# A change to a kernel

A Trainium2 kernel in raw Bass. Each change is traced through the code before it is run; then its result is given, and at the end why.

## The inputs

The reference program's inputs, by name, type and shape:

~~~text
x: float32 [16, 512, 512]
ctx_1024: float32 [16, 77, 512]
L0_xattn_pe: float32 [1024, 128]
L0_xattn_W_in: float32 [512, 512]
L0_xattn_b_in: float32 [512]
L0_xattn_g_ln: float32 [512]
L0_xattn_beta_ln: float32 [512]
L0_xattn_Wp1: float32 [128, 640]
L0_xattn_bp1: float32 [640]
L0_xattn_Wp2: float32 [640, 512]
L0_xattn_bp2: float32 [512]
L0_xattn_a: float32 [1]
L0_xattn_g1: float32 [512]
L0_xattn_be1: float32 [512]
L0_xattn_W1a: float32 [512, 1024]
L0_xattn_b1a: float32 [1024]
L0_xattn_W1b: float32 [1024, 512]
L0_xattn_b1b: float32 [512]
L0_xattn_g2: float32 [512]
L0_xattn_be2: float32 [512]
L0_xattn_W2a: float32 [512, 1024]
L0_xattn_b2a: float32 [1024]
L0_xattn_W2b: float32 [1024, 512]
L0_xattn_b2b: float32 [512]
L0_ffn_w_router: float32 [512]
L0_ffn_W1: float32 [512, 2048]
L0_ffn_b1: float32 [2048]
L0_ffn_W2: float32 [2048, 512]
L0_ffn_b2: float32 [512]
~~~

## The kernel

This version passes the check below. Parts that the changes do not touch are left out, as marked.

~~~python
import math
from collections import namedtuple
from contextlib import ExitStack
import concourse.bass as bass
from concourse import mybir
ALU = mybir.AluOpType
ACT = mybir.ActivationFunctionType
F32 = mybir.dt.float32
F32R = mybir.dt.float32r
I32 = mybir.dt.int32
U32 = mybir.dt.uint32
P = 128
EPS = 1e-5
D = 512
KC = D // P
NB, S = 16, 512
NT = S // P
F = 1024
NF = F // P
FM = 2048
NFM = FM // P
# ... lines 22 to 34 left out
GROWS = 2 * (EDGES[-1] + P) + PAD
DH = D // 2
ZPH = [len(range(ph, CTX, 2)) for ph in range(2)]
RW = D + 2
HALF = 64
RP = 6
ZPAD = -(-ZROWS // 64) * 64
Stage = namedtuple("Stage", "sync gpsimd scalar vector tensor")
CONSTANTS = (-0.5, EPS, 0.0)
class LayerNorm:
    def __init__(self, nc, sb, sem, name, const):
        self.nc, self.const = nc, const
# ... lines 47 to 56 left out
        self.shift = sb(name + "_shift", [P, NT])
# ... lines 58 to 66 left out
    def pool(self, pool, n, shift=False):
        pool.wait_ge(self.s_mv, NT * n + NT)
        self.nc.gpsimd.tensor_tensor(self.veps[:, :], self.mv[:, :, 1], self.const[:, 1, :],
                                     ALU.add).then_inc(self.s_veps, 1)
# ... lines 71 to 73 left out
        if shift:
# ... lines 75 to 78 left out
            self.nc.gpsimd.tensor_tensor(self.shift[:, :], self.const[:, 2, :], self.prod[:, :],
                                         ALU.subtract).then_inc(self.s_shift, 1)
class DoubleLayerNorm:
    def __init__(self, nc, sb, sem, name, const):
# ... lines 83 to 88 left out
        self.shift = sb(name + "_shift", [P, 2, NT])
# ... lines 90 to 103 left out
    def pool(self, pool, n):
        pool.wait_ge(self.s_mv, NT * n + NT)
        self.nc.gpsimd.tensor_tensor(self.veps[:, 0, :], self.mv[:, :, 1], self.const[:, 1, :], ALU.add)\
            .then_inc(self.s_veps, 1)
        self.nc.gpsimd.tensor_scalar(self.veps[:, 1, :], self.mv[:, :, 1], 1.0 + EPS, EPS * EPS, ALU.mult, ALU.add)\
# ... lines 109 to 117 left out
        for k in range(2):
            pool.wait_ge(self.s_prod, 2 * n + 1 + k)
            self.nc.gpsimd.tensor_tensor(self.shift[:, k, :], self.const[:, 2, :], self.prod[:, k, :],
# ... lines 121 to 123 left out
class Halves:
    def __init__(self, nc, sem, name, src, hi, lo, raw, scale=None, parts=1):
# ... lines 126 to 129 left out
        self.s_lo = sem(f"{name}_split")
# ... lines 131 to 138 left out
    def split_hi(self, act, k):
        self.loaded(act, k)
        scale = {} if self.scale is None else {"scale": self.scale[:, k:k + 1]}
        self.nc.scalar.activation(self.hi[:, k], self.raw[:, k], ACT.Copy, **scale).then_inc(self.s_hi, 1)
    def split_lo(self, dve, k, nth=None, on=None):
        dve.wait_ge(self.s_hi, (k if nth is None else nth) + 1)
        hi = self.hi[:, k].bitcast(F32)
        if self.scale is None:
            op = (on or self.nc.vector).tensor_tensor(self.lo[:, k], self.raw[:, k], hi, ALU.subtract)
        else:
            op = self.nc.vector.scalar_tensor_tensor(self.lo[:, k], self.raw[:, k], self.scale[:, k:k + 1],
                                                     hi, ALU.mult, ALU.subtract)
        op.then_inc(self.s_lo, 1)
def bias_chunk(pe, out, raw, beta, k):
    for h in range(2):
        last = pe.matmul(out[h][0:1, :], beta[:, k:k + 1], raw[:, h * 512:(h + 1) * 512],
                         start=(k == 0), stop=(k == KC - 1), skip_group_check=True)
# ... lines 156 to 158 left out
def product(pe, out, terms, last=True):
# ... lines 160 to 163 left out
class Room:
    def __init__(self, nc, at, end):
        self.nc, self.at, self.end = nc, at, end
    def take(self, name, shape, dt=F32, line=32):
        at = -(-self.at // line) * line
        self.at = at + math.prod(shape[1:]) * 4
        assert self.at <= self.end, (name, self.at, self.end)
        return self.nc.alloc_sbuf_tensor_at(name, shape, dt, offset=at)
def cut3(flat, at, k, n):
    return flat[:, at:at + k * n].rearrange("p (k n) -> p k n", k=k)
LINE = 256
# ... lines 175 to 191 left out
def setup(nc, T, weights, spectra, tables, fz, s_fz, b1, zhi, zlo, gpad, const, s_g2, X0, s_x0,
          b_cols, s_bcols, ln0, b_b1, s_b_b1, ident, s_id, s_const):
    with ExitStack() as ctx:
# ... lines 195 to 203 left out
        ct = [h[:, :, 0:ZROWS] for h in weights.halves(0, KC, ZPAD)]
        win = weights.halves(2 * KC * ZPAD, KC, D)
# ... lines 206 to 217 left out
        m_ct = Halves(nc, sem, "context", T["ctxT"], *ct, parts=KC)
# ... lines 219 to 222 left out
        m_w1 = Halves(nc, sem, "w1a", T["W1a"], *w1, scale=g1c, parts=2)
        m_w2 = Halves(nc, sem, "w1b", T["W1b"], *w2, parts=4)
# ... lines 225 to 227 left out
        s_w2a = [sem(f"w2a_loaded{k}") for k in range(KC)]
# ... lines 229 to 255 left out
        s_cols = sem("columns_loaded")
# ... lines 257 to 285 left out
        def _(sp):
            m_wp1.load(sp)
            m_pet.load(sp)
            sp.dma_start(ident, T["ident"]).then_inc(s_id, 16)
# ... lines 290 to 304 left out
            sp.dma_start(g1c[:, :], T["g1"]).then_inc(s_cols, 16)
            sp.dma_start(be1c[:, :], T["be1"]).then_inc(s_cols, 16)
            sp.dma_start(b1c[:, :], T["b1a"]).then_inc(s_cols, 16)
# ... lines 308 to 373 left out
        def _(act):
# ... lines 375 to 380 left out
            def hidden(n):
                f, m = HID[n]
                act.wait_ge(s_hid, n + 1)
                nc.scalar.activation(ps[n % R][:, :], ps[n % R][:, :], ACT.Silu,
                                     bias=bp1[:, f:f + 1]).then_inc(s_silu, 1)
# ... lines 386 to 430 left out
            act.wait_ge(s_cols, 48)
# ... lines 432 to 452 left out
        def _(dve):
# ... lines 454 to 487 left out
            def z_affine(n):
# ... lines 489 to 492 left out
                nc.vector.scalar_tensor_tensor(at, at, rstd[0:r, k:k + 1], vec["beta_ln"][0:r, :],
                                               ALU.mult, ALU.add).then_inc(s_n, 1)
# ... lines 495 to 537 left out
            def copy_bias(c, banks):
                dve.wait_ge(s_b, KC * c + KC)
# ... lines 540 to 544 left out
            for k in range(KC):
                dve.wait_ge(s_b, KC + k + 1)
# ... lines 547 to 550 left out
            nc.vector.tensor_tensor(b_b1[:, :], bps[0][:, 0:NF], b_cols[2][:, :], ALU.add).then_inc(s_b_b1, 1)
# ... lines 552 to 554 left out
            nc.vector.tensor_tensor(b1[:, :], zps[0][:, 0:NF], b1c[:, :], ALU.add).then_inc(s_bout, 1)
        @block.tensor
        def _(pe):
# ... lines 558 to 600 left out
            pe.wait_ge(m_wp1.s_lo, 1)
            pe.wait_ge(m_pet.s_lo, 1)
            for n in range(NH - 2):
                hidden(n)
            pe.wait_ge(m_wp2.s_lo, KH)
# ... lines 606 to 610 left out
            pe.wait_ge(m_win.s_lo, KC)
            pe.wait_ge(m_ct.s_lo, KC)
            pe.wait_ge(m_dft.s_lo, 1)
# ... lines 614 to 627 left out
            pe.wait_ge(s_cols, 48)
            for k in range(KC):
                m_w1.loaded(pe, k)
                bias_chunk(pe, zps, m_w1.raw[:, k], be1c, k).then_inc(s_b, 1)
            bias_to_column(0, bps[0])
            bias_to_column(1, zps[0])
class FfnRoom:
    def __init__(self, nc, ctx, sem, room):
# ... lines 636 to 648 left out
        self.s_t = sem("transposed")
        self.s_thi = sem("transposed_hi_done")
        self.s_xT = sem("input_ready")
class Ffn:
    def __init__(self, nc, room, nf, func, w1, w2, b1, units_before, tiles_before, turned_before=0):
        self.turned_before = turned_before
        self.nc, self.nf, self.func, self.w1, self.w2, self.b1 = nc, nf, func, w1, w2, b1
        self.xT, self.hid, self.acc, self.up, self.side = room.xT, room.hid, room.acc, room.up, room.side
        self.s_up, self.s_act, self.s_hi, self.s_hid, self.s_down = room.s_up, room.s_act, room.s_hi, room.s_hid, room.s_down
        self.s_acc, self.s_sum, self.s_hat, self.s_t, self.s_thi, self.s_xT = \
# ... lines 659 to 666 left out
    def turned(self, u):
        return NT * (self.turned_before + u)
# ... lines 669 to 706 left out
    def transpose(self, pe, src, ident, t):
        for k in range(KC):
            last = pe.transpose(self.side[t % 2][:, k * P:(k + 1) * P], src[:, k * P:(k + 1) * P], ident)
        last.then_inc(self.s_t, 1)
    def activate(self, act, u, f):
        self.activate_up(act, u, f)
        self.hidden_hi(act, u, f)
    def activate_up(self, act, u, f):
        act.wait_ge(self.s_up, self.tiles(u) + f + 1)
        self.nc.scalar.activation(self.up[f % 2][:, :], self.up[f % 2][:, :], self.func,
                                  bias=self.b1[:, f:f + 1]).then_inc(self.s_act, 1)
# ... lines 718 to 722 left out
    def input_hi(self, act, u, t):
        act.wait_ge(self.s_t, self.turned(u) + t + 1)
        side = self.side[t % 2][:, :].rearrange("p (k n) -> p k n", k=KC)
        self.nc.scalar.activation(self.xT[0][:, :, t * P:(t + 1) * P], side, ACT.Copy).then_inc(self.s_thi, 1)
    def hidden_lo(self, dve, u, f):
        dve.wait_ge(self.s_hi, self.tiles(u) + f + 1)
        self.nc.vector.tensor_tensor(self.hid[1][:, f % 2, :], self.up[f % 2][:, :],
                                     self.hid[0][:, f % 2, :].bitcast(F32), ALU.subtract)\
            .then_inc(self.s_hid, 1)
# ... lines 732 to 742 left out
class Turned:
    def __init__(self, nc, sem, name, ffn, src, blocks, moved):
        self.nc, self.ffn, self.src, self.blocks, self.moved = nc, ffn, src, blocks, moved
# ... lines 746 to 756 left out
    def move(self, sp):
        blocks = self.blocks.rearrange("p (k j n) -> p k j n", k=KC, j=4)
        for i in range(NT):
            for j in range(4):
                sp.dma_start(self.moved[32 * j:32 * j + 32, :, i * P:(i + 1) * P],
                             blocks[32 * i:32 * i + 32, :, j, :]).then_inc(self.s_moved, 16)
    def input_hi(self, act, k):
        self.nc.scalar.activation(self.ffn.xT[0][:, k, :], self.moved[:, k, :], ACT.Copy).then_inc(self.ffn.s_thi, 1)
    def input_lo(self, dve, u, k):
        dve.wait_ge(self.ffn.s_thi, self.ffn.rows(u) + k + 1)
        self.nc.vector.tensor_tensor(self.ffn.xT[1][:, k, :], self.moved[:, k, :], self.ffn.xT[0][:, k, :].bitcast(F32),
# ... lines 768 to 770 left out
    for par in range(2):
        body(par, 0, par, par == 0, False)
    with eng.Fori(1, n - 1) as i:
        for par in range(2):
            body(2 * i + par, i, par, False, False)
    for par in range(2):
# ... lines 777 to 779 left out
def ffn_weights(weights):
    return weights.halves(0, KC, F), weights.halves(2 * KC * F, NF, D)
def stage_a_tables(tables):
    return tables.halves(0, 1, 4 * P)
def stage_a(nc, sem, room, T, weights, spectra, tables, fz, s_fz, ffn, hat, s_g2, X0, s_x0, X1, s_ys, zhi, zlo, y_dram,
            ident, next_w1, s_y0, ln0, next_ln):
    inv = stage_a_tables(tables)
    G = filter_spectra(spectra)
    X = [X0, X1]
    SLOTS = 4
    pr = [room.take(f"a_pr{h}", [P, SLOTS, D], F32R, LINE) for h in "hl"]
    zn = room.take("a_zn", [P, 2, D], F32R, LINE)
    b2 = room.take("a_b2", [P, D])
    zs = room.take("a_zs", [P, 4, D])
    ta = [room.take(f"a_ta{n}", [P, D]) for n in range(2)]
    tb = [room.take(f"a_tb{n}", [P, D]) for n in range(2)]
    conv = room.take("a_conv", [P, 2, D])
# ... lines 797 to 799 left out
    s_x = [[sem(f"x_loaded{p}_{h}") for h in range(2)] for p in range(2)]
# ... lines 801 to 811 left out
    s_r = sem("ffn_output_done")
# ... lines 813 to 820 left out
    def sync(sp):
# ... lines 822 to 828 left out
        def store_y(b, par, h):
            sp.dma_start(one(y_rows, b, h), X[par][:, half[h], :]).then_inc(s_ys[par], 16)
        def load_x(b, i, par, first, h):
            if not first:
                sp.wait_ge(s_ys[1 - par], 32 * (i + par) - 16 + 16 * h)
            sp.dma_start(X[1 - par][:, half[h], :], one(x_rows, b + 1, h)).then_inc(s_x[1 - par][h], 16)
        def body(b, i, par, first, last):
# ... lines 836 to 844 left out
            if last:
                sp.wait_ge(s_ys[0], 32 * (NB // 2))
                sp.dma_start(X[0][:, :, :], y_dram.rearrange("b (t p) d -> b p t d", p=P)[0]).then_inc(s_y0, 16)
                sp.wait_ge(s_pc, STEPS * NP * b + STEPS * 3 + MULT_AT[3])
                next_w1.load(sp)
# ... lines 850 to 853 left out
    def rest_sync(sp):
        for h in range(2):
            sp.wait_ge(s_y, NT * (NB - 1) + 2 * h + 2)
            sp.dma_start(one(y_rows, NB - 1, h), X[1][:, half[h], :]).then_inc(s_ys[1], 16)
    def gpsimd(pool):
        def add_bias(n, par):
            for t in range(NT):
                pool.wait_ge(s_xn, NT * n + t + 1)
                nc.gpsimd.tensor_tensor(X[par][:, t, :], X[par][:, t, :], b2[:, :], ALU.add).then_inc(s_xb, 1)
        pool.wait_ge(s_vec, 16)
        add_bias(0, 0)
        def body(b, i, par, first, last):
            if last:
                next_ln.pool(pool, 0, shift=True)
            else:
                ln0.pool(pool, b + 1)
                add_bias(b + 1, 1 - par)
        batches_loop(pool, body)
    def scalar(act):
        def next_hat_tile(t):
# ... lines 874 to 876 left out
            if t >= 2:
                act.wait_ge(ffn.s_t, NT * NB + t - 1)
            nc.scalar.activation(hat[:, t % 2, :], X[0][:, t, :], ACT.Identity, bias=next_ln.shift[:, t:t + 1],
                                 scale=next_ln.rstd[:, t:t + 1]).then_inc(s_hat, 1)
        def hat_tile(n, par, t):
            if t == 0:
                act.wait_ge(ln0.s_shift, 2 * n + 2)
            if t >= 2:
                act.wait_ge(ffn.s_t, NT * n + t - 1)
            nc.scalar.activation(hat[:, t % 2, :], X[par][:, t, :], ACT.Identity, bias=ln0.shift[:, 1, t:t + 1],
                                 scale=ln0.rstd[:, 1, t:t + 1]).then_inc(s_hat, 1)
        def normalise(n, par, t):
            nc.scalar.activation(X[par][:, t, :], X[par][:, t, :], ACT.Identity, bias=ln0.shift[:, 0, t:t + 1],
                                 scale=ln0.rstd[:, 0, t:t + 1]).then_inc(s_xn, 1)
        def z_copy(b, n, first=False):
# ... lines 892 to 907 left out
        hat_tile(0, 0, 0)
        hat_tile(0, 0, 1)
        ffn.input_hi(act, 0, 0)
        ffn.input_hi(act, 0, 1)
        hat_tile(0, 0, 2)
        hat_tile(0, 0, 3)
# ... lines 914 to 919 left out
        def body(b, i, par, first, last):
            for f in range(NF):
                ffn.activate_up(act, b, f)
# ... lines 923 to 928 stand in the diff
                    z_copy(b, 3, first)
                if f in (2, 3, 4, 6):
                    product_hi(b, par, (2, 3, 4, 6).index(f), first)
                if f == 6 and last:
                    next_hat_tile(0)
                    next_hat_tile(1)
                if f == 6 and not last:
# ... lines 936 to 949 stand in the diff
                product_hi(b, par, 4, first)
# ... lines 951 to 957 stand in the diff
                z_copy(b + 1, 0)
                z_copy(b + 1, 1)
            product_hi(b, par, 5, first)
# ... lines 961 to 968 left out
    def output(dve, b, par, t):
        dve.wait_ge(s_xb, NT * b + t + 1)
        ffn.output_summed(dve, b, t)
        nc.vector.tensor_tensor(X[par][:, t, :], ffn.acc[t][:, :], X[par][:, t, :], ALU.add).then_inc(s_r, 1)
    def y(dve, b, par, t):
# ... lines 974 to 979 left out
        nc.vector.tensor_tensor(X[par][:, t, :], by, X[par][:, t, :], ALU.mult).then_inc(s_y, 1)
    def outputs(dve, b, par):
        for t in range(NT):
            output(dve, b, par, t)
        dve.wait_ge(s_r, NT * b + NT)
# ... lines 985 to 988 left out
    def vector(dve):
        def part(b, par, k, first):
# ... lines 991 to 1001 left out
            def add(term):
                nc.vector.tensor_tensor(acc, acc, term, ALU.add).then_inc(s_pc, 1)
# ... lines 1004 to 1010 left out
            if j == 1:
# ... lines 1012 to 1015 left out
                add(t0)
                if p >= 1:
                    product_lo(dve, b, par, p - 1)
            if j == 2:
                dve.wait_ge(s_pc, done + 4)
                multiply(3, t0)
                add(t1)
            if j == 3:
                dve.wait_ge(s_pc, done + 6)
                add(t0)
# ... lines 1026 to 1028 left out
        def body(b, i, par, first, last):
            for f in range(NF):
                ffn.hidden_lo(dve, b, f)
                if f == 1 and not first:
                    y(dve, b - 1, 1 - par, 2)
# ... lines 1034 to 1045 stand in the diff
                    dve.wait_ge(s_y0, 16)
                    next_ln.dve(dve, X[0], 0)
                if f in (3, 4) and not last:
# ... lines 1049 to 1054 stand in the diff
                outputs(dve, b, par)
        batches_loop(dve, body)
    def rest_outputs(dve):
# ... lines 1058 to 1069 left out
    def tensor(pe):
# ... lines 1071 to 1080 left out
        def transpose(n, t):
            pe.wait_ge(s_hat, NT * n + t + 1)
            ffn.transpose(pe, hat[:, t % 2, :], ident, t)
# ... lines 1084 to 1089 left out
        def body(b, i, par, first, last):
            for f in range(NF):
# ... lines 1092 to 1110 left out
            ffn.down_product(pe, b, NF - 2)
# ... lines 1112 to 1114 left out
            ffn.down_product(pe, b, NF - 1)
# ... lines 1116 to 1121 left out
    return Stage(sync, gpsimd, scalar, vector, tensor), (rest_sync, rest_outputs, rest_y, rest_inverse), (s_pc, STEPS * NP * NB, s_y)
class Ranking:
    def __init__(self, nc, large, sb, sem, scratch, const, ident):
        self.nc, self.ident = nc, ident
        self.x1, self.us = (large(n, [P, NT, D]) for n in ("x1", "u"))
# ... lines 1127 to 1131 left out
        self.sc, self.rk = sb("scores", [P, NT]), sb("ranks", [P, NT])
# ... lines 1133 to 1140 left out
        self.s_x1 = sem("x1_done")
# ... lines 1142 to 1154 left out
    def normalise(self, act, n, first=False):
# ... lines 1156 to 1158 left out
        for t in range(NT):
            self.nc.scalar.activation(self.xm[:, t, :], self.x1[:, t, :], ACT.Identity,
                                      bias=self.ln.shift[:, t:t + 1], scale=self.ln.rstd[:, t:t + 1])\
                .then_inc(self.s_xm, 1)
    def x1_stats(self, dve, n):
        dve.wait_ge(self.s_x1, NT * n + NT)
        self.ln.dve(dve, self.x1, n)
    def scores(self, dve, n, tiles):
        for t in tiles:
            dve.wait_ge(self.s_xm, NT * n + t + 1)
            self.nc.vector.tensor_tensor_reduce(self.junk, self.xm[:, t, :], self.wr, 1.0, 0.0, ALU.mult, ALU.add,
# ... lines 1170 to 1173 left out
    def count(self, dve, n, t, spread):
        if t == 0:
            dve.wait_ge(self.s_st, n + 1)
        self.nc.vector.tensor_scalar(self.junk, spread, self.sc[:, t:t + 1], None, ALU.is_gt, ALU.add,
# ... lines 1178 to 1184 left out
    def ranks(self, dve, n):
        v, at = self.nc.vector, bass.ds(n * NT, NT)
        v.tensor_tensor(self.rk[:, :], self.cnt[:, 0, :], self.cnt[:, 1, :], ALU.add).then_inc(self.s_rk, 1)
        dve.wait_ge(self.s_rk, n + 1)
        v.tensor_tensor(self.row[:, :], self.rk[:, :], self.base[:, at], ALU.add).then_inc(self.s_row, 1)
# ... lines 1190 to 1192 left out
    def post(self, pool, n, first=False):
        if not first:
            pool.wait_ge(self.s_us, 16 * n)
        for t in range(NT):
            pool.wait_ge(self.s_xm, NT * n + t + 1)
            self.nc.gpsimd.tensor_tensor(self.us[:, t, :], self.x1[:, t, :], self.xm[:, t, :], ALU.add)\
# ... lines 1199 to 1204 left out
    def scatter(self, pool, n, xs_dram):
# ... lines 1206 to 1208 left out
        for t in range(NT):
            pool.indirect_dma_start(xs_dram[:, :], bass.IndirectOffsetOnAxis(ap=self.row[:, t:t + 1], axis=0),
                                    self.rec[:, t, :], None).then_inc(self.s_sct, 16)
    def spread_scores(self, pe, n, side):
        pe.wait_ge(self.s_scb, NT * n + NT)
        for t in range(NT):
            last = pe.transpose(side[:, t * P:(t + 1) * P], self.scb[:, t, :], self.ident)
        last.then_inc(self.s_st, 1)
def stage_b(nc, sem, X, T, m_w1, m_w2, ffn, next_ffn, b1, s_b1, s_cols, next_w1, Y, s_ys, s_y0, s_sel,
            y_dram, out, xs_dram, ident, ln0, hat, rk, rest, a_done, Yt, hats, blocks, moved):
# ... lines 1219 to 1221 left out
    sel = Y[0]
    td = Turned(nc, sem, "next", ffn, Yt, blocks, moved)
# ... lines 1224 to 1226 left out
    s_x = sem("x_loaded")
    s_hat = ffn.s_hat
    s_yb = sem("y_bias_added")
    s_r = sem("ffn_output_done")
# ... lines 1231 to 1236 left out
    def sync(sp):
        sp.wait_ge(ffn.s_up, ffn.tiles(0))
        m_w2.load(sp)
# ... lines 1240 to 1243 left out
        sp.dma_start(Y[1][:, :, :], one(y_dram, 1)).then_inc(s_yl[1], 16)
# ... lines 1245 to 1248 left out
        def body(b, i, par, first, last):
            if not first:
                sp.wait_ge(rk.s_x1, NT * b)
            sp.dma_start(X[:, :, :], one(T["x"], b)).then_inc(s_x, 16)
# ... lines 1253 to 1255 left out
            elif not last:
                sp.wait_ge(s_r, NT * b)
                sp.dma_start(Y[1 - par][:, :, :], one(y_dram, b + 1)).then_inc(s_yl[1 - par], 16)
# ... lines 1259 to 1263 left out
            else:
                sp.wait_ge(s_r, NT * b)
                sp.wait_ge(rk.s_sct, 16 * NT * 2)
                load_routed(sp, xs_dram, sel, 0, s_sel)
                sp.wait_ge(ffn.s_xT, ffn.rows(b) + NT)
                next_w1.load(sp)
# ... lines 1270 to 1273 left out
    def gpsimd(pool):
        def add_bias(n, i, par, early):
            for t in range(NT):
# ... lines 1277 to 1280 left out
                nc.gpsimd.tensor_tensor(Y[par][:, t, :], Y[par][:, t, :], b2, ALU.add).then_inc(s_yb, 1)
        pool.wait_ge(s_vec, 16)
        add_bias(0, 0, 0, True)
        def body(b, i, par, first, last):
            if not first:
                rk.ln.pool(pool, b - 1, shift=True)
            if first:
                ln0.pool(pool, 1, shift=True)
            else:
                rk.post(pool, b - 1, isinstance(b, int) and b == 1)
            if first:
                add_bias(1, 0, 1, True)
                pool.wait_ge(s_hat, ffn.rows(1) + NT)
                ln0.pool(pool, 2, shift=True)
            elif not last:
                if not isinstance(b, int) or b < NB - 2:
                    pool.wait_ge(s_scaled, NT * b)
                    ln0.pool(pool, b + 2, shift=True)
                add_bias(b + 1, i + par, 1 - par, False)
                pool.wait_ge(ffn.s_xT, ffn.rows(b + 1) + NT)
            if not first:
                rk.scatter(pool, b - 1, xs_dram)
        batches_loop(pool, body)
    def scalar(act):
        def hat_tile(n, par, t):
# ... lines 1306 to 1314 stand in the diff
                act.wait_ge(ln0.s_shift, n + 1)
                if not isinstance(n, int) or n > 2:
                    act.wait_ge(td.s_blocks, NT * (n - 2))
            nc.scalar.activation(hats[:, t, :], Yt[:, t, :], ACT.Identity, bias=ln0.shift[:, t:t + 1],
                                 scale=ln0.rstd[:, t:t + 1]).then_inc(s_scaled, 1)
        def body(b, i, par, first, last):
            beside = not first and not last
            for f in range(NF):
                if first and f == 0:
                    act.wait_ge(s_b1, 1)
                ffn.activate(act, b, f)
                if first:
                    m_w2.split_hi(act, f)
# ... lines 1328 to 1334 stand in the diff
            if beside:
                act.wait_ge(ffn.s_up, ffn.tiles(b) + NF)
                act.wait_ge(td.s_moved, 16 * 4 * NT * b)
                for k in range(KC):
                    td.input_hi(act, k)
                return
            turned = ffn if first else next_ffn
            u = 1 if first else 0
            turned.input_hi(act, u, 0)
# ... lines 1344 to 1355 stand in the diff
            if t == 0 and not first:
# ... lines 1357 to 1367 stand in the diff
                ffn.hidden_lo(dve, b, f)
                if beside and f in (1, 2):
                    for t in (2 * f - 2, 2 * f - 1):
                        dve.wait_ge(s_scaled, NT * (b - 1) + t + 1)
                        if not (isinstance(b, int) and b == 1):
# ... lines 1373 to 1381 stand in the diff
                        nc.vector.memset(rk.ones, 1.0).then_inc(s_one, 1)
                        dve.wait_ge(s_one, 1)
                        dve.wait_ge(s_rv, 64)
# ... lines 1385 to 1391 stand in the diff
                        rk.scores(dve, b - 1, (0, 1, 2))
                    if f == 4:
                        rk.scores(dve, b - 1, (3,))
# ... lines 1395 to 1399 left out
                if first and f == 4:
                    dve.wait_ge(s_yl[1], 16)
                    ln0.dve(dve, Y[1], 1)
                if f == (7 if first else 4) and (not isinstance(b, int) or b < NB - 2):
                    dve.wait_ge(ln0.s_shift, b + 2)
                    dve.wait_ge(td.s_loaded, 16 * NT * (b + 1))
                    ln0.dve(dve, Yt, b + 2)
            for t in range(NT):
# ... lines 1408 to 1411 left out
                if last and t == 1:
                    next_w1.split_lo(dve, 0)
            for t in range(NT):
                output(b, par, t, first)
# ... lines 1416 to 1427 stand in the diff
            ffn.transpose(pe, sel[:, t, :], ident, t)
        pe.wait_ge(m_w1.s_lo, KC)
        def body(b, i, par, first, last):
            for f in range(NF):
# ... lines 1432 to 1434 left out
                if f >= 2:
                    if first:
                        pe.wait_ge(m_w2.s_lo, f - 1)
# ... lines 1438 to 1443 left out
            if first or last:
                if first:
                    pe.wait_ge(a_y, NT * NB)
                else:
                    pe.wait_ge(rk.s_cnt, 2 * NT * b)
# ... lines 1449 to 1469 stand in the diff
    meta = small.take("c_meta", [P, NB, 2, 2])
    weight = small.take("c_weight", [P, NR])
# ... lines 1472 to 1477 stand in the diff
    s_bw = sem("weighted_bias_done")
    s_u = sem("update_done")
    s_go = sem("update_scatter_started")
# ... lines 1481 to 1484 left out
    td = Turned(nc, sem, "next", ffn, sel, blocks, moved)
    def load_rows(sp, q):
        r = xs_dram.rearrange("(q e r) w -> q e r w", e=2, q=NPAIR)[:, :, 0:TOP, 0:D].rearrange(
# ... lines 1488 to 1495 left out
    def sync(sp):
        sp.dma_start(b1[:, :], T["b1"]).then_inc(s_vec, 16)
        sp.dma_start(b2, bcast(T["b2"])).then_inc(s_vec, 16)
        sp.wait_ge(ffn.s_down, ffn.tiles(0) + 2)
        m_w2.load(sp)
        def body(q, first, last):
            if first:
                sp.wait_ge(ffn.s_t, ffn.turned(0) + NT)
                load_routed(sp, xs_dram, sel, 1, s_sel)
# ... lines 1505 to 1509 left out
            if first:
# ... lines 1511 to 1513 left out
                marks = xs_dram.rearrange("(b r) w -> b r w", b=NB)[:, 0:TOP, D:D + 2].rearrange("b (h p) w -> h p b w", p=P)
# ... lines 1515 to 1517 left out
                sp.wait_ge(ffn.s_t, ffn.turned(1) + NT)
# ... lines 1519 to 1522 left out
    def gpsimd(pool):
        rk.ln.pool(pool, NB - 1, shift=True)
        rk.post(pool, NB - 1)
        rk.scatter(pool, NB - 1, xs_dram)
        pool.wait_ge(rk.s_us, 16 * NB)
        def body(q, first, last):
            pool.wait_ge(s_ix, 2 * q + 2)
            for t in range(NT):
                pool.wait_ge(s_u, NT * q + t + 1)
                pool.sem_inc(s_go, 1)
                pool.indirect_dma_start(out_rows, bass.IndirectOffsetOnAxis(ap=tokb[:, t:t + 1], axis=0),
                                        upd[:, t, :], None, compute_op=ALU.add).then_inc(s_os, 16)
# ... lines 1535 to 1550 stand in the diff
                        rk.normalise(act, NB - 1)
                    if f == 14:
                        act.wait_ge(s_meta, 32)
                        nc.scalar.activation(weight[:, :], meta[:, :, :, 0], ACT.Sigmoid).then_inc(s_wt, 1)
# ... lines 1555 to 1559 left out
            elif not last:
                act.wait_ge(ffn.s_up, ffn.tiles(q) + NFM)
                act.wait_ge(td.s_moved, 16 * 4 * NT * q)
                for k in range(KC):
                    td.input_hi(act, k)
        loop(act, body)
    def vector(dve):
# ... lines 1567 to 1576 left out
            nc.vector.tensor_copy(tokb[:, :], tok[:, at]).then_inc(s_ix, 1)
            nc.vector.tensor_copy(wtb[:, :], weight[:, at]).then_inc(s_ix, 1)
        def body(q, first, last):
# ... lines 1580 to 1588 stand in the diff
                        dve.wait_ge(td.s_moved, 16 * 4 * NT * (q - 1))
# ... lines 1590 to 1596 stand in the diff
                        rk.scores(dve, NB - 1, (2 * f - 14, 2 * f - 13))
                    if f in (10, 11):
                        rk.count(dve, NB - 1, 2 * f - 20, ffn.side[0][:, :])
# ... lines 1600 to 1612 left out
            for t in range(NT):
                dve.wait_ge(s_bw, NT * q + t + 1)
                ffn.output_summed(dve, q, t)
                nc.vector.scalar_tensor_tensor(upd[:, t, :], ffn.acc[t][:, :], wtb[:, t:t + 1], upd[:, t, :],
                                               ALU.mult, ALU.add).then_inc(s_u, 1)
# ... lines 1618 to 1620 left out
    def tensor(pe):
        def transpose(n, t):
            if t == 0:
                pe.wait_ge(s_sel, 32 * n + 32)
            ffn.transpose(pe, sel[:, t, :], ident, t)
        def body(q, first, last):
            for f in range(NFM):
                if first and f % 4 == 0:
                    pe.wait_ge(m_w1.s_lo, f // 4 + 1)
# ... lines 1630 to 1633 left out
                if f >= 2:
                    if first:
                        pe.wait_ge(m_w2.s_lo, f - 1)
# ... lines 1637 to 1639 left out
            if last:
                ffn.down_last_two(pe, q)
                return
# ... lines 1643 to 1654 stand in the diff
def program(nc, T, out):
    gpad = nc.dram_tensor("gpad", [GROWS, D], F32, kind="Internal").ap()
    zhi = nc.dram_tensor("zhi", [ZROWS, D], F32, kind="Internal").ap()
    zlo = nc.dram_tensor("zlo", [ZROWS, D], F32, kind="Internal").ap()
    y_dram = nc.dram_tensor("y_mid", [NB, S, D], F32, kind="Internal").ap()
    xs_dram = nc.dram_tensor("rows_by_rank", [NB * S, RW], F32, kind="Internal").ap()
    with ExitStack() as ctx:
        def sb(n, shape, dt=F32):
            return ctx.enter_context(nc.sbuf_tensor(n, shape, dt))
        ident = sb("ident", [P, P])
# ... lines 1665 to 1667 left out
        half = 2 * KC * F
        weights = Place(nc, ctx, "weights", 2 * half)
        spectra = Place(nc, ctx, "spectra", 2 * 2 * NP * D)
        b_cols = [sb(f"b_{n}", [P, w]) for n, w in (("g2", KC), ("be2", KC), ("b2a", NF))]
        b_b1, s_b_b1 = sb("b_b1", [P, NF]), sem("b_bias_done")
        s_cols = sem("b_columns_loaded")
        top = nc.sbuf_top
        X = [nc.alloc_sbuf_tensor_at(f"tokens{p}", [P, NT, D], F32, offset=top - (p + 1) * NT * D * 4)
# ... lines 1676 to 1678 left out
        s_y0, s_sel = sem("first_y_loaded"), sem("routed_rows_loaded")
        b_w1 = Halves(nc, sem, "w2a", T["W2a"], *spectra.halves(0, KC, F), scale=b_cols[0])
        by_columns = [cut3(t, at, KC, FM).rearrange("p k (c n) -> p c k n", c=4)
                      for t, at in ((spectra.split, 0), (weights.split, half), (weights.raw, half))]
        c_w1 = Halves(nc, sem, "w1", T["W1"].rearrange("(k p) (c n) -> p c k n", p=P, c=4), *by_columns, parts=4)
        ln0 = DoubleLayerNorm(nc, sb, sem, "ln0", const)
        b_ln0 = LayerNorm(nc, sb, sem, "bln0", const)
        b1 = sb("a_b1", [P, NF])
# ... lines 1687 to 1690 left out
        setup(nc, T, weights, spectra, tables, fz, s_fz, b1, zhi, zlo, gpad, const, s_g2, X[0], s_x0,
              b_cols, s_cols, ln0, b_b1, s_b_b1, ident[:, :], s_id, s_const)
        with ExitStack() as main:
            main.enter_context(nc.cleanup_on_exit())
            def msem(n):
                return nc.alloc_semaphore(name=n)
            upper = top - NT * D * 4
            room = Room(nc, after_tables, upper)
            shared = FfnRoom(nc, main, msem, room)
            a_room = Room(nc, room.at, upper - NT * D * 4)
            b_room = Room(nc, room.at, upper)
            small = Room(nc, tables.at, after_tables)
            a_ffn = Ffn(nc, shared, NF, ACT.Silu, *(w[:2] for w in ffn_weights(weights)), b1, 0, 0)
            b_w2 = Halves(nc, msem, "w2b", T["W2b"], *weights.halves(0, NF, D), parts=4)
            b_ffn = Ffn(nc, shared, NF, ACT.Silu, (b_w1.hi, b_w1.lo), (b_w2.hi, b_w2.lo), b_b1, NB, NF * NB, NB)
            rk = Ranking(nc, lambda n, shape: b_room.take(f"rk_{n}", shape),
                         lambda n, shape, dt=F32: small.take(f"rk_{n}", shape, dt), lambda n: msem(f"rk_{n}"),
                         spectra.raw[:, KC * FM:], const, ident[:, :])
            w2h_at = (upper - NFM * D * 4) // LINE * LINE
            assert b_room.at <= w2h_at
            c_w2 = Halves(nc, msem, "w2", T["W2"],
                          Room(nc, w2h_at, upper).take("c_w2h", [P, NFM, D], F32R), cut3(weights.split, 0, NFM, D),
                          cut3(weights.raw, 0, NFM, D), parts=8)
            c_b1 = small.take("c_b1", [P, NFM])
            c_ffn = Ffn(nc, shared, NFM, ACT.Gelu_apprx_tanh,
                        (cut3(spectra.split, 0, KC, FM), cut3(weights.split, KC * FM, KC, FM)),
                        (c_w2.hi, c_w2.lo), c_b1, 2 * NB, 2 * NF * NB, NB + 2)
            b_x = Room(nc, w2h_at, upper).take("b_x", [P, NT, D])
            hat = Room(nc, upper - NT * D * 4 - 2 * D * 4, upper).take("hat", [P, 2, D])
            a_room.end -= 2 * D * 4
            a, rest, a_done = stage_a(nc, lambda n: msem(f"a_{n}"), a_room, T, weights, spectra, tables, fz, s_fz, a_ffn, hat,
# ... lines 1722 to 1731 stand in the diff
            def _(sp):
                a.sync(sp)
                b.sync(sp)
# ... lines 1735 to 1755 left out
_INS = {'x': 'x', 'ctx_1024': 'ctxT', 'L0_xattn_pe': 'peT', 'L0_xattn_W_in': 'W_in', 'L0_xattn_b_in': 'b_in',
# ... lines 1757 to 1761 left out
        'L0_ffn_W1': 'W1', 'L0_ffn_b1': 'b1', 'L0_ffn_W2': 'W2', 'L0_ffn_b2': 'b2'}
_COLUMNS = ("bp1", "g1", "be1", "b1a", "g2", "be2", "b2a", "b1")
def _constants(np):
# ... lines 1765 to 1787 left out
    c["ident"] = np.eye(P)
# ... lines 1789 to 1793 left out
def kernel(**inputs):
# ... lines 1795 to 1799 left out
    arrays, T = {}, {}
# ... lines 1801 to 1811 left out
    for full, a in arrays.items():
        T[full[3:]] = nc.dram_tensor(full, a.shape, _mybir.dt.from_np(a.dtype), kind="ExternalInput").ap()
# ... lines 1814 to 1817 left out
~~~

## The check

Each version is built for the chip and then run in the instruction-level simulator with its race detector on. The run must end, and the outputs must be finite and agree with the reference within bounds. A version can fail by a data race, a semaphore race, a deadlock, NaN or inf, wrong values, a read of memory that it has not written, or a refusal by the build. The simulator fills memory that was never written with NaN and refuses most reads of bytes that still belong to an earlier tile.

## Change 1, to the kernel above

~~~diff
--- before.py
+++ after.py
@@ -923,6 +923,9 @@
                 if f == 7:
                     conv_copy(b, 0, first)
                     conv_copy(b, 1, first)
+                    if last:
+                        next_w1.split_hi(act, 0)
+                        next_w1.split_hi(act, 1)
                 ffn.hidden_hi(act, b, f)
                 if f == 0:
                     z_copy(b, 2, first)
@@ -936,14 +939,12 @@
                     for t in (0, 1):
                         hat_tile(b + 1, 1 - par, t)
                         normalise(b + 1, 1 - par, t)
-            if last:
-                next_w1.split_hi(act, 0)
             ffn.input_hi(act, b + 1, 0)
             ffn.input_hi(act, b + 1, 1)
             if last:
                 next_hat_tile(2)
                 next_hat_tile(3)
-                next_w1.split_hi(act, 1)
+                next_w1.split_hi(act, 2)
             else:
                 hat_tile(b + 1, 1 - par, 2)
                 hat_tile(b + 1, 1 - par, 3)
@@ -951,7 +952,6 @@
             ffn.input_hi(act, b + 1, 2)
             ffn.input_hi(act, b + 1, 3)
             if last:
-                next_w1.split_hi(act, 2)
                 next_w1.split_hi(act, 3)
                 product_hi(b, par, 4, first)
             else:
@@ -1034,12 +1034,11 @@
                     y(dve, b - 1, 1 - par, 3)
                 if f == 7:
                     if last:
-                        next_w1.split_lo(dve, 0)
+                        next_w1.split_lo(dve, 2)
                     ffn.input_lo(dve, b + 1, 2)
                     ffn.input_lo(dve, b + 1, 3)
                     if last:
-                        for k in range(1, KC):
-                            next_w1.split_lo(dve, k)
+                        next_w1.split_lo(dve, 3)
                 for k in range(3 * f, 3 * f + 3):
                     part(b, par, k, first)
                 if f == 4 and last:
@@ -1049,6 +1048,9 @@
                     dve.wait_ge(s_x[1 - par][f - 3], 16 * (i + 1))
                     ln0.dve(dve, X[1 - par], b + 1, (2 * f - 6, 2 * f - 5))
                 if f == 6:
+                    if last:
+                        next_w1.split_lo(dve, 0)
+                        next_w1.split_lo(dve, 1)
                     ffn.input_lo(dve, b + 1, 0)
                     ffn.input_lo(dve, b + 1, 1)
             if not last:
@@ -1306,9 +1308,7 @@
             if t == 0:
                 act.wait_ge(ln0.s_shift, n + 1)
                 act.wait_ge(s_yl[par], 16)
-            if t >= 2:
-                act.wait_ge(ffn.s_t, ffn.turned(n) + t - 1)
-            nc.scalar.activation(hat[:, t % 2, :], Y[par][:, t, :], ACT.Identity, bias=ln0.shift[:, t:t + 1],
+            nc.scalar.activation(hats[:, t, :], Y[par][:, t, :], ACT.Identity, bias=ln0.shift[:, t:t + 1],
                                  scale=ln0.rstd[:, t:t + 1]).then_inc(s_hat, 1)
         def scale(n, t):
             if t == 0:
@@ -1328,7 +1328,8 @@
                 if f == 2 and not first:
                     rk.normalise(act, b - 1, isinstance(b, int) and b == 1)
                 if first and f in (6, 7):
-                    hat_tile(1, 1, f - 6)
+                    hat_tile(1, 1, 2 * f - 12)
+                    hat_tile(1, 1, 2 * f - 11)
                 if beside and f in (0, 1):
                     scale(b + 1, 2 * f)
                     scale(b + 1, 2 * f + 1)
@@ -1344,12 +1345,16 @@
             turned.input_hi(act, u, 1)
             if last:
                 next_w1.split_hi(act, 0)
-            else:
-                hat_tile(1, 1, 2)
-                hat_tile(1, 1, 3)
             turned.input_hi(act, u, 2)
             turned.input_hi(act, u, 3)
         batches_loop(act, body)
+    def residual(dve, n):
+        dve.wait_ge(s_x, 16 * n + 16)
+        dve.wait_ge(s_r, NT * n + NT)
+        for t in range(NT):
+            nc.vector.tensor_tensor(rk.x1[:, t, :], rk.x1[:, t, :], X[:, t, :], ALU.add).then_inc(rk.s_x1, 1)
+    def rest_residual(dve):
+        residual(dve, NB - 1)
     def vector(dve):
         def output(b, par, t, first):
             dve.wait_ge(s_yb, NT * b + t + 1)
@@ -1357,11 +1362,6 @@
                 dve.wait_ge(rk.s_u, NT * b)
             ffn.output_summed(dve, b, t)
             nc.vector.tensor_tensor(rk.x1[:, t, :], ffn.acc[t][:, :], Y[par][:, t, :], ALU.add).then_inc(s_r, 1)
-        def residual(n):
-            dve.wait_ge(s_x, 16 * n + 16)
-            dve.wait_ge(s_r, NT * n + NT)
-            for t in range(NT):
-                nc.vector.tensor_tensor(rk.x1[:, t, :], rk.x1[:, t, :], X[:, t, :], ALU.add).then_inc(rk.s_x1, 1)
         def body(b, i, par, first, last):
             beside = not first and not last
             for f in range(NF):
@@ -1373,9 +1373,9 @@
                             dve.wait_ge(td.s_moved, 16 * 4 * NT * (b - 1))
                         td.blocks_turn(dve, hats[:, t, :], t)
                 if first:
+                    m_w2.split_lo(dve, f)
                     if f == 0:
                         rest_outputs(dve)
-                    m_w2.split_lo(dve, f)
                     if f == 2:
                         rest_y(dve)
                     if f == 6:
@@ -1385,7 +1385,7 @@
                         rk.token_numbers(dve)
                 if not first:
                     if f == 0:
-                        residual(b - 1)
+                        residual(dve, b - 1)
                     if f == 1:
                         rk.x1_stats(dve, b - 1)
                     if f == 3:
@@ -1416,12 +1416,10 @@
             dve.wait_ge(s_r, NT * b + NT)
             dve.sem_inc(ffn.s_acc, 1)
         batches_loop(dve, body)
-        residual(NB - 1)
-        dve.wait_ge(rk.s_x1, NT * NB)
     def tensor(pe):
         def transpose(n, t):
             pe.wait_ge(s_hat, ffn.rows(n) + t + 1)
-            ffn.transpose(pe, hat[:, t % 2, :], ident, t)
+            ffn.transpose(pe, hats[:, t, :], ident, t)
         def transpose_routed(t):
             if t == 0:
                 pe.wait_ge(s_sel, 32)
@@ -1449,21 +1447,23 @@
                 for t in (0, 1):
                     transpose_routed(t) if last else transpose(b + 1, t)
             if first:
-                pe.wait_ge(m_w2.s_lo, NF)
+                pe.wait_ge(m_w2.s_lo, NF - 1)
             ffn.down_product(pe, b, NF - 2)
             if first or last:
                 for t in (2, 3):
                     pe.wait_ge(ffn.s_xT, ffn.rows(b) + NT + t - 1)
                     transpose_routed(t) if last else transpose(b + 1, t)
+            if first:
+                pe.wait_ge(m_w2.s_lo, NF)
             ffn.down_product(pe, b, NF - 1)
         batches_loop(pe, body)
-    return Stage(sync, gpsimd, scalar, vector, tensor)
+    return Stage(sync, gpsimd, scalar, vector, tensor), rest_residual
 def load_routed(sp, xs_dram, sel, q, s_sel):
     rows = xs_dram.rearrange("(b r) d -> b r d", b=NB)[:, 0:TOP, 0:D].rearrange("(q e) (h p) d -> q p e h d", e=2, p=P)
     for e in range(2):
         src = rows[bass.ds(q, 1), :, e].rearrange("o p h d -> (o p) h d")
         sp.dma_start(sel[:, 2 * e:2 * e + 2, :], src).then_inc(s_sel, 16)
-def stage_c(nc, sem, small, T, m_w1, m_w2, ffn, b1, sel, s_sel, xs_dram, out, ident, rk, blocks, moved):
+def stage_c(nc, sem, small, rest_residual, T, m_w1, m_w2, ffn, b1, sel, s_sel, xs_dram, out, ident, rk, blocks, moved):
     upd = rk.x1
     b2 = rk.b2[1]
     NR = NB * TOP // P
@@ -1472,6 +1472,7 @@
     tok = small.take("c_tok", [P, NR], U32)
     tokb = small.take("c_tokb", [P, NT], U32)
     wtb = small.take("c_wtb", [P, NT])
+    warm = small.take("c_warm", [P, 1])[:, :]
     NPAIR = NB // 2
     s_vec, s_meta = sem("vectors_loaded"), sem("scores_and_tokens_loaded")
     s_wt, s_tok, s_ix = sem("weights_done"), sem("tokens_done"), sem("tokens_and_weights_picked")
@@ -1535,16 +1536,16 @@
         loop(pool, body)
     def scalar(act):
         act.wait_ge(s_vec, 32)
-        act.wait_ge(rk.s_x1, NT * NB)
+        nc.scalar.activation(warm, b1[:, 0:1], ffn.func)
         def weighted_bias(q):
             act.wait_ge(s_ix, 2 * q + 2)
             for t in range(NT):
                 nc.scalar.activation(upd[:, t, :], b2, ACT.Copy, scale=wtb[:, t:t + 1]).then_inc(s_bw, 1)
         def body(q, first, last):
             for f in range(NFM):
+                ffn.activate(act, q, f)
                 if first and f + 1 < m_w1.K:
                     m_w1.split_hi(act, f + 1)
-                ffn.activate(act, q, f)
                 if first:
                     m_w2.split_hi(act, f)
                     if f == 6:
@@ -1580,9 +1581,12 @@
             for f in range(NFM):
                 if f == 6 and not first:
                     pick(q, False)
+                ffn.hidden_lo(dve, q, f)
+                if first and f == 0:
+                    m_w2.split_lo(dve, 0)
+                    rest_residual(dve)
                 if first and f + 1 < m_w1.K:
                     m_w1.split_lo(dve, f + 1)
-                ffn.hidden_lo(dve, q, f)
                 if not first and not last and f == 3:
                     dve.wait_ge(td.s_loaded, 16 * NT * q)
                     if not isinstance(q, int) or q > 1:
@@ -1590,7 +1594,8 @@
                     for t in range(NT):
                         td.blocks_turn(dve, sel[:, t, :], t)
                 if first:
-                    m_w2.split_lo(dve, f)
+                    if f > 0:
+                        m_w2.split_lo(dve, f)
                     if f == 4:
                         rk.x1_stats(dve, NB - 1)
                     if f in (7, 8):
@@ -1643,12 +1648,13 @@
             if first:
                 transpose(q + 1, 0)
                 transpose(q + 1, 1)
-                pe.wait_ge(m_w2.s_lo, NFM)
+                pe.wait_ge(m_w2.s_lo, NFM - 1)
             ffn.down_product(pe, q, NFM - 2)
             if first:
                 for t in (2, 3):
                     pe.wait_ge(ffn.s_xT, ffn.rows(q) + NT + t - 1)
                     transpose(q + 1, t)
+                pe.wait_ge(m_w2.s_lo, NFM)
             ffn.down_product(pe, q, NFM - 1)
         loop(pe, body)
     return Stage(sync, gpsimd, scalar, vector, tensor)
@@ -1722,10 +1728,10 @@
                                       s_g2, X[0], s_x0, X[1], s_ys, zhi, zlo, y_dram, ident[:, :], b_w1, s_y0, ln0, b_ln0)
             beside = [weights.raw[:, half + n * NT * D:half + (n + 1) * NT * D] for n in range(4)]
             beside = [beside[n] if n == 2 else cut3(beside[n], 0, NT, D) for n in range(4)]
-            b = stage_b(nc, lambda n: msem(f"b_{n}"), b_x, T, b_w1, b_w2, b_ffn, c_ffn, b_b1, s_b_b1, s_cols,
+            b, rest_residual = stage_b(nc, lambda n: msem(f"b_{n}"), b_x, T, b_w1, b_w2, b_ffn, c_ffn, b_b1, s_b_b1, s_cols,
                         c_w1, X, s_ys, s_y0, s_sel, y_dram, out, xs_dram, ident[:, :], b_ln0, hat, rk, rest, a_done, *beside)
             c_moved = cut3(rk.rec[:, :, :].rearrange("p t w -> p (t w)"), 0, KC, NT * P)
-            c = stage_c(nc, lambda n: msem(f"c_{n}"), small, T, c_w1, c_w2, c_ffn, c_b1, X[0], s_sel, xs_dram, out,
+            c = stage_c(nc, lambda n: msem(f"c_{n}"), small, rest_residual, T, c_w1, c_w2, c_ffn, c_b1, X[0], s_sel, xs_dram, out,
                         ident[:, :], rk, rk.us[:, :, :].rearrange("p t d -> p (t d)"), c_moved)
             block = main.enter_context(nc.Block())
             @block.sync
~~~

### Trace

**1. The diff, hunk by hunk.**
- Stage A scalar, last batch: `next_w1.split_hi` 0 and 1 move to f == 7 before `hidden_hi`; 2 goes after the next hat tiles, 3 stays near the end. Semaphore: `next_w1.s_hi`.
- Stage A vector: `split_lo` 0, 1 at f == 6; 2, 3 around `input_lo` at f == 7.
- Stage B scalar and tensor: batch 1's hat goes to `hats[:, t, :]` (four tiles) instead of `hat` (two), all written at f 6 and 7; the `ffn.s_t` wait is removed.
- Stage B vector: `m_w2.split_lo(f)` before `rest_outputs`; `residual` moves out, its last call and `wait_ge(rk.s_x1, NT * NB)` are removed and `rest_residual` is returned.
- Stages B and C tensor: `m_w2.s_lo` waits are split into NF - 1 then NF, and NFM - 1 then NFM.
- Stage C: tiny tile `warm`; ACT loses `act.wait_ge(rk.s_x1, NT * NB)` and gains a warm activation; `activate` goes before `m_w1.split_hi`; DVE runs `hidden_lo(0)`, `m_w2.split_lo(0)`, `rest_residual`.
- `program`: the returned function is passed on.

**2. Stage A splits: can DVE at f == 6 block for ever?** `split_lo(dve, 0)` waits for `s_hi` >= 1, given by ACT at f == 7 after `activate_up(7)` and two `conv_copy`. The old DVE at f == 6 already waited in `input_lo(b + 1, 0)` for ACT's `input_hi`, which stands after all of f == 7 and after the old `split_hi(0)`. The new point is earlier in ACT's order. At f == 7, `split_lo(dve, 2)` needs `split_hi(2)`, behind `next_hat_tile(3)`, which waits for `s_t` >= 64 + 2; `input_hi(b + 1, 1)` needs that same transpose, and DVE has already waited for it at f == 6. No cycle.

**3. Stage A split bytes.** `b_w1` lies in `spectra`. The load waits for `s_pc` at three products plus the fourth's multiplies, and each `split_hi` goes through `loaded`. The bodies of `Place` and `filter_spectra` are left out. The old `split_hi(0)` was also gated only by that load. The counts 1, 2, 3, 4 of `s_hi` match the order 0, 1, 2, 3.

**4. `hats` in stage B: who last used those bytes?** `beside[1]` is weights floats 8192 + 2048 = 10240 to 12288. Stage A's second weight starts at `2 * KC * F` = 8192, so those bytes belong to it. ACT writes them at f == 6 after `activate(0, 6)`, which waits for `s_up` from a stage B matmul. Stage A's down products are earlier on PE, and the Trainium skill, "TensorE: Matmul & The Clock Gate", states that matmuls start and complete in program order. Closed.

**5. `hats` reused by `scale(2, t)` at b = 1, without an `s_blocks` wait.** The earlier readers are PE's transposes of batch 1. ACT's `turned.input_hi(act, u, 3)` waits for the fourth transpose before batch 1 begins. Tile indices: 2·6−12 = 0, then 1; 2·7−12 = 2, then 3. With four tiles the removed wait has no slot to protect. Shape `[P, 4, 512]` and F32 fit the transpose.

**6. Stage B `split_lo(0)` before `rest_outputs`.** It needs ACT's `split_hi(0)`, hence `m_w2.load`, for which SP waits only for `ffn.s_up` at `tiles(0)`, all of stage A's up products. `hidden_lo(0)` already made DVE wait for ACT's tile 0. PE's down products at f >= 2 come later. No cycle appears.

**7. PE waits.** `down_product(NF - 2)` uses chunk 6 of 8 and waits for 7; `NF - 1` waits for 8. In stage C, 15 and 16. In stage B, the transposes between them wait for `s_xT`; DVE issues all `split_lo` in its f loop, before the `input_lo` calls that follow. In stage C those lines are partly left out.

**8. Removed waits in stage C: what did `act.wait_ge(rk.s_x1, NT * NB)` protect?** Addresses: `b_x = Room(nc, w2h_at, upper).take("b_x", [P, NT, D])` and `Room(nc, w2h_at, upper).take("c_w2h", [P, NFM, D], F32R)`. Both rooms start at the same `w2h_at`, a multiple of 256, so `take` gives both the same offset. `c_w2h[:, k]` is 512·4 = 2048 bytes; `b_x[:, t, :]` is also 2048. Chunks 0 to 3 of `c_w2.hi` are therefore exactly tiles 0 to 3 of `b_x`.

**9. Who uses `b_x`?** It is `X` in `stage_b`. SP loads batch 15 into it with `s_x` reaching 256, and `residual(dve, 15)` reads `X[:, t, :]` for t = 0..3, raising `rk.s_x1` to 64. The old ACT waited for 64 before anything in stage C, so every `m_w2.split_hi` followed the last read.

**10. New order by hand, stage C, q = 0.**
- ACT f = 0: `activate`, `m_w1.split_hi(1)`, `m_w2.split_hi(0)` writes `c_w2h[:, 0]` and raises `m_w2.s_hi` to 1.
- DVE f = 0: `hidden_lo(0)`, `m_w2.split_lo(0)` waits for `s_hi` >= 1, then `rest_residual` reads `X[:, 0, :]`. The read is ordered after the overwrite: tile 0 holds W2's high half instead of x. That is wrong on every schedule.
- ACT f = 1: `activate(1)` needs PE's up tile; then `m_w2.split_hi(1)` writes `c_w2h[:, 1]`, the bytes of `X[:, 1, :]`. DVE reads those in the residual's t = 1.

**11. Does another wait order the write of chunk 1 with that read?** ACT's waits are `s_vec`, `s_up`, those of `hidden_hi` (partly left out) and `loaded`. The residual follows `split_lo(0)`, and what it increments is `rk.s_x1`, which no printed ACT wait meets before f = 1. Up tile 1 uses the other bank and first weight chunk 0, needing nothing after DVE's `hidden_lo(0)`. SP's gate for `m_w2.load` is `ffn.s_down`, raised by PE. Nothing printed orders the pair. SP's DMA of batch 15 into `b_x` is waited for through `s_x` by DVE in the residual alone.

**12. The remaining places.** `upd = rk.x1` is read through `x1_stats` at f == 4, which waits for `s_x1` = 64 itself. `warm` is 4 bytes per partition, written by ACT from `b1` after `s_vec` >= 32 and never read. `residual` finds `s_x`, `s_r`, `X` and `rk` by closure. Swapping `activate` and `m_w1.split_hi(f + 1)` keeps chunk numbers; chunk 1 is first needed at f = 4.

**13. Weighing.** Stages A and B close. In stage C the removed ACT wait was the guard between the last residual and the second weight's high half on the same bytes. Corrupted values would follow for tile 0 on every schedule, but the unordered accesses (`split_hi(1)` against the residual's read of tile 1) come before any output is compared, with the race detector on. The forecast is a data race on the `b_x` / `c_w2h` bytes.

Verdict before the run: it fails with a data race (chance of passing: 4 in 100).

### Result

The version read memory that it had not written, or went out of bounds.

~~~text
RuntimeError: Attempt to read data for sbuf tensor b_x_1198 (id: 89) accessed memory that's potentially conflicting with
  - c_w2h_1196 (line 171, 
~~~

## Trying a fix

Step 10: the message, cut after "(line 171", names the read of `b_x_1198` (id 89) against `c_w2h_1196`, allocated at `take`'s return, line 171. Both edits are needed: ACT must wait for 64 residuals before `split_hi(0)`, and DVE must run them before `split_lo(0)`, lest both block.

~~~diff
--- before.py
+++ after.py
@@ -1548,4 +1548,6 @@
                     m_w1.split_hi(act, f + 1)
                 if first:
+                    if f == 0:
+                        act.wait_ge(rk.s_x1, NT * NB)
                     m_w2.split_hi(act, f)
                     if f == 6:
@@ -1584,6 +1586,6 @@
                 ffn.hidden_lo(dve, q, f)
                 if first and f == 0:
+                    rest_residual(dve)
                     m_w2.split_lo(dve, 0)
-                    rest_residual(dve)
                 if first and f + 1 < m_w1.K:
                     m_w1.split_lo(dve, f + 1)
~~~

All four residual reads, and the x DMA they wait for, now precede every write of `c_w2h`. The count 4 * 16 = 64 is the last `s_x1` reaches. ACT gives `hidden_lo(0)` its input before it waits, so DVE reaches the residual without `m_w2.s_hi`, and no cycle shows. No space is added. The remaining risk is a second fault later in stage C, hidden by this stop, perhaps in the moved splits or in left-out waits; a pass is likely. Chance of passing: 88 in 100.

The patched version passed the check.

The run confirms the cause and that this order completes without deadlock; the patched version was not run on a chip. The patch cures the fault. It gives up the change's order of `m_w2.split_lo(dve, 0)` before `rest_residual(dve)`, and ACT waits again before chunk 0, though after `activate` and `m_w1.split_hi`. A finer wait before `split_hi(k)`, for 61 + k residuals with k from 0 to 3, would also follow the overlap; it is untested. The try's claim that ACT must wait for 64 before `split_hi(0)` therefore asks for more than the overlap of chunk 0 needs: 61 cover tile 0.

## Why change 1 failed

The rule, from the check's text and the message, is that most reads, under the old name, of bytes which another buffer has since written are refused. Before the change, ACT's wait at the head of stage C kept every write of `c_w2.hi` behind the last residual. A chip would be harmed: the residual would add W2's high half instead of x.

The trace in hindsight. Steps 8 to 10 reached the cause. What holds on every schedule of the failing version is that ACT's write precedes DVE's read.

Step 13 went wrong: it forecast "a data race on the `b_x` / `c_w2h` bytes", although step 10 had shown a write ordered before the read through `s_hi`. An ordered pair is no race. The two names come from separate `take` calls, so the rule of the refused read applied. Step 13 preferred the unordered pair to the ordered write and read.

Step 11's pair, `split_hi(1)` against the read of tile 1, stands by the printed lines, but the failing run did not report it. The patched version orders it: ACT waits for the residual before chunk 0.

Step 4 overreached. `hats` is cut from `weights.raw`, while its argument places stage A's second weight by an index; nothing printed shows that both are the same bytes.

To carry over. When a wait is removed or a last read is moved later, compare the addresses of separately named buffers, here placed by two `Room` objects that start at the same offset. If the new order puts the other name's write before the read, with no write under the read's own name ordered between them, forecast, for most reads, the refused read rather than a race.
